# First-chunk scheduling of weight transposes, row units and gather DMAs in the raw-Bass DLRM kernel, with all weight transposes moved to the gram PSUM banks

A Trainium2 kernel in raw Bass, reviewed for correctness before it was run.

## The reference

~~~python
import numpy as np
import jax
import jax.numpy as jnp
def _softmax(x, axis=-1):
    return jax.nn.softmax(x, axis=axis)
def _gelu(x):
    return jax.nn.gelu(x, approximate=True)
def _silu(x):
    return jax.nn.silu(x)
def _sigmoid(x):
    return jax.nn.sigmoid(x)
def _layernorm(x, axis=-1, eps=1e-05):
    m = jnp.mean(x, axis=axis, keepdims=True)
    v = jnp.var(x, axis=axis, keepdims=True)
    return (x - m) / jnp.sqrt(v + eps)
def _scatter_add(tgt, idx, src, axis=0):
    return tgt.at[idx].add(src)
def _segment_sum(src, seg, n):
    return jax.ops.segment_sum(src, seg, n)
kernel_name = 'mk_rec_standalone_d1_rec_r8_69cc1f'
def setup_inputs(seed: int=0):
    np.random.seed(seed)
    _w = jnp.asarray
    def _rec_inputs():
        import jax
        import jax.numpy as jnp
        _rk = jax.random.key(seed)
        r_bottom_output = -0.000185639 + 0.999941 * jax.random.normal(jax.random.fold_in(_rk, 1), (2048, 27, 128), jnp.float32)
        r_bottom_mlp_output = -1.39393e-06 + 0.999914 * jax.random.normal(jax.random.fold_in(_rk, 2), (2048, 128), jnp.float32)
        return (r_bottom_output, r_bottom_mlp_output)
    r_bottom_output, r_bottom_mlp_output = _rec_inputs()
    def _L0_rec_setup():
        import jax, jax.numpy as jnp
        import numpy as np
        B, F, D = (4096, 27, 128)
        NUM_PAIRS = F * (F - 1) // 2
        NUM_INTER = D + NUM_PAIRS + 1
        MLP_SIZES = [1024, 1024, 512, 256]
        OUT_DIM = 1
        _TRIL_I, _TRIL_J = np.tril_indices(F, -1)
        def _interact(bottom_output, bottom_mlp_output):
            dots = jnp.einsum('bfd,bgd->bfg', bottom_output, bottom_output)
            pairs = dots[:, _TRIL_I, _TRIL_J]
            pad = jnp.zeros((bottom_mlp_output.shape[0], 1), bottom_mlp_output.dtype)
            return jnp.concatenate([bottom_mlp_output, pairs, pad], axis=1)
        key = jax.random.key(seed)
        ks = jax.random.split(key, 16)
        inp = {'bottom_output': jax.random.normal(ks[0], (B, F, D), jnp.float32), 'bottom_mlp_output': jax.random.normal(ks[1], (B, D), jnp.float32)}
        dims = [NUM_INTER] + MLP_SIZES
        k = 2
        for li in range(len(MLP_SIZES)):
            fan_in, fan_out = (dims[li], dims[li + 1])
            w = jax.random.normal(ks[k], (fan_out, fan_in), jnp.float32) / np.sqrt(fan_in)
            if li == 0:
                w = w.at[:, -1].set(0.0)
            inp[f'w{li}'] = w
            inp[f'b{li}'] = jnp.zeros((fan_out,), jnp.float32)
            k += 1
        inp['w_out'] = jax.random.normal(ks[k], (OUT_DIM, MLP_SIZES[-1]), jnp.float32) / np.sqrt(MLP_SIZES[-1])
        inp['b_out'] = jnp.zeros((OUT_DIM,), jnp.float32)
        return inp
    _L0_rec_all = _L0_rec_setup()
    _L0_rec_in = {k: v for k, v in _L0_rec_all.items() if k in ('w0', 'b0', 'w1', 'b1', 'w2', 'b2', 'w3', 'b3', 'w_out', 'b_out')}
    del _L0_rec_all
    return {'r_bottom_output': r_bottom_output, 'r_bottom_mlp_output': r_bottom_mlp_output, 'L0_rec_w0': _L0_rec_in['w0'], 'L0_rec_b0': _L0_rec_in['b0'], 'L0_rec_w1': _L0_rec_in['w1'], 'L0_rec_b1': _L0_rec_in['b1'], 'L0_rec_w2': _L0_rec_in['w2'], 'L0_rec_b2': _L0_rec_in['b2'], 'L0_rec_w3': _L0_rec_in['w3'], 'L0_rec_b3': _L0_rec_in['b3'], 'L0_rec_w_out': _L0_rec_in['w_out'], 'L0_rec_b_out': _L0_rec_in['b_out']}
def reference(r_bottom_output, r_bottom_mlp_output, L0_rec_w0, L0_rec_b0, L0_rec_w1, L0_rec_b1, L0_rec_w2, L0_rec_b2, L0_rec_w3, L0_rec_b3, L0_rec_w_out, L0_rec_b_out):
    import jax
    import jax.numpy as jnp
    def _L0_rec_ref(bottom_output, bottom_mlp_output, w0, b0, w1, b1, w2, b2, w3, b3, w_out, b_out):
        import jax, jax.numpy as jnp
        import numpy as np
        B, F, D = (4096, 27, 128)
        NUM_PAIRS = F * (F - 1) // 2
        NUM_INTER = D + NUM_PAIRS + 1
        MLP_SIZES = [1024, 1024, 512, 256]
        OUT_DIM = 1
        _TRIL_I, _TRIL_J = np.tril_indices(F, -1)
        def _interact(bottom_output, bottom_mlp_output):
            dots = jnp.einsum('bfd,bgd->bfg', bottom_output, bottom_output)
            pairs = dots[:, _TRIL_I, _TRIL_J]
            pad = jnp.zeros((bottom_mlp_output.shape[0], 1), bottom_mlp_output.dtype)
            return jnp.concatenate([bottom_mlp_output, pairs, pad], axis=1)
        x = _interact(bottom_output, bottom_mlp_output)
        for w, b in ((w0, b0), (w1, b1), (w2, b2), (w3, b3)):
            x = jax.nn.relu(x @ w.T + b)
        return x @ w_out.T + b_out
    y = _L0_rec_ref(r_bottom_output, r_bottom_mlp_output, L0_rec_w0, L0_rec_b0, L0_rec_w1, L0_rec_b1, L0_rec_w2, L0_rec_b2, L0_rec_w3, L0_rec_b3, L0_rec_w_out, L0_rec_b_out)
    return y
_drawn_inputs = setup_inputs
def setup_inputs(seed=0):
    import zlib
    import numpy as np
    out = dict(_drawn_inputs(seed))
    spreads = {'L0_rec_b0': (0.0, 0.8),
     'L0_rec_b1': (0.0, 0.8),
     'L0_rec_b2': (0.0, 0.761),
     'L0_rec_b3': (0.0, 0.678)}
    factors = {}
    for name, (base, spread) in spreads.items():
        noise = np.random.default_rng([zlib.crc32(name.encode()), seed]).standard_normal(out[name].shape)
        drawn = base * np.exp(spread * noise) if base else spread * noise
        out[name] = jnp.asarray(drawn.astype(out[name].dtype))
    for name, factor in factors.items():
        out[name] = (out[name] * factor).astype(out[name].dtype)
    return out
~~~

## The kernel before

This version passed the check below.

~~~python
from contextlib import ExitStack
import concourse.bass as bass
from concourse import mybir
F32 = mybir.dt.float32
F32R = mybir.dt.float32r
ALU = mybir.AluOpType
ACT = mybir.ActivationFunctionType
BATCH, FEATS, DIM = 2048, 27, 128
PAIRS = FEATS * (FEATS - 1) // 2
LAYERS = [(DIM + PAIRS + 1, 1024), (1024, 1024), (1024, 512), (512, 256)]
P = 128
CHUNK = 256
CHUNKS = BATCH // CHUNK
GROUP = 4
RUN = CHUNK // GROUP
GROUP_ROWS = GROUP * FEATS
QUAD = 32
UNIT_GROUPS = 4
UNIT_COLS = UNIT_GROUPS * GROUP_ROWS
UNITS = RUN // UNIT_GROUPS
ROWS_RING = 4
K_TILES = [-(-k // P) for k, _ in LAYERS]
M_TILES = [m // P for _, m in LAYERS]
TILE0 = [sum(K_TILES[j] * M_TILES[j] for j in range(n)) for n in range(5)]
K_LAST = LAYERS[0][0] - 3 * P
W0_GROUPS = TILE0[1] // 4
W_GROUPS = TILE0[4] // 4 + 1
W0_ALL, SMALL, W1_ALL = list(range(W0_GROUPS)), [W0_GROUPS], list(range(9, 25))
W2_ALL, W3_ALL = list(range(25, 33)), list(range(33, 35))
ORDER = W0_ALL + SMALL + W1_ALL + W2_ALL + W3_ALL
BEFORE_CHUNK, LATE_WEIGHTS = ORDER.index(W1_ALL[0]), ORDER.index(W2_ALL[0])
FIRST_SLOT = [sum(M_TILES[:n]) for n in range(4)]
SLOTS = sum(M_TILES)
LAST_LAYER = [(0, 0, 3), (1, 0, 2), (0, 3, 4), (1, 2, 4)]
ACC_RING, TURN_RING, GRAM_RING = 2, 2, 2
GRAM_BANKS = 2
XT_RING, XT_LAG = 4, 2
assert ACC_RING + TURN_RING + GRAM_RING * GRAM_BANKS == 8 and SLOTS % ACC_RING == 0
HOOK, FIRST_HOOK = 9, 6
GATHER_AFTER, LATE_FROM = 4, 4
FULL_ROWS = 112
EARLY_SLOTS = 8
ACT_QUADS = 3
OUT_UNIT = 2
def groups_for(layer, m):
    first = ORDER.index([W0_ALL, W1_ALL, W2_ALL, W3_ALL][layer][0])
    return first + (m + 1) * K_TILES[layer] // 4
def slot_of(layer, m):
    return FIRST_SLOT[layer] + m
def pair_pieces():
    out = []
    for a in range(1, FEATS):
        q, b = a * (a - 1) // 2, 0
        while b < a:
            n = min(a - b, P - (q + b) % P)
            out.append((a, b, n, q + b))
            b += n
    return out
PIECES = pair_pieces()
PIECES_OF = [sum(q // P == t for _, _, _, q in PIECES) for t in range(3)]
def unit_steps(n):
    steps, g = [], n - XT_LAG
    if n < UNITS:
        steps.append(("turn", n))
    if g >= 1:
        steps.append(("sum", g - 1))
    if g >= 0:
        steps.append(("gram", g))
    if g == UNITS - 1:
        steps.append(("sum", g))
    return steps
def first_steps():
    steps = []
    for u in range(UNITS + XT_LAG):
        steps += unit_steps(u)
    steps.append(("mlp",))
    for n in range(BEFORE_CHUNK):
        steps.append(("weights", n))
        if n == GATHER_AFTER:
            steps.append(("gather",))
    return steps + [("pairs",)]
def first_hooks():
    def groups(n0, n1):
        return [[("weights", n)] for n in range(n0, n1)]
    hooks, late = groups(BEFORE_CHUNK, LATE_WEIGHTS), groups(LATE_WEIGHTS, W_GROUPS)
    for u in range(UNITS + XT_LAG):
        hooks.append(unit_steps(u))
        if u >= LATE_FROM and late:
            hooks.append(late.pop(0))
    return hooks + late
def chunk_steps(gram, first=False):
    steps, done = [], 0
    hooks = first_hooks() if first else [unit_steps(u) for u in range(UNITS + XT_LAG)] if gram else []
    every = FIRST_HOOK if first else HOOK
    hooks.reverse()
    for layer in range(3):
        for m in range(M_TILES[layer]):
            if (layer, m) == (2, 2) and gram:
                assert not hooks
                steps.append(("mlp",))
            k = 0
            while k < K_TILES[layer]:
                n = K_TILES[layer] - k
                if layer < 2:
                    n = min(n, (every - done % every) // 3)
                steps.append(("mm", layer, m, k, k + n))
                k += n
                done += 3 * n
                if layer < 2 and done % every == 0 and hooks:
                    steps.extend(hooks.pop())
                if done == OUT_UNIT * every:
                    steps.append(("out",))
    if gram:
        steps.append(("pairs",))
    steps += [("mm", 3, m, k0, k1) for m, k0, k1 in LAST_LAYER]
    return steps
def dlrm_program(nc, x, x_mlp, w0, b0, w1, b1, w2, b2, w3, b3, w_out, b_out, y):
    weights = [w0, w1, w2, w3]
    biases = [b0, b1, b2, b3]
    with ExitStack() as ctx:
        def sb(name, shape, dt=F32):
            return ctx.enter_context(nc.sbuf_tensor(name, shape, dt))
        def sem(name):
            return ctx.enter_context(nc.semaphore(name))
        def shared(*specs):
            with ExitStack() as inner:
                return [inner.enter_context(nc.sbuf_tensor(n, s, F32)) for n, s in specs]
        w_hi = sb("w_hi", [P, TILE0[4] * P], F32R)
        w_raw, = shared(("w_raw", [P, TILE0[4] * P]))
        w_lo = sb("w_lo", [P, TILE0[4] * P], F32R)
        x0 = sb("x0", [P, 4, 2, CHUNK], F32R)
        pairs = sb("pairs", [P, 3, CHUNK])
        h_full = sb("h_full", [P, 2, CHUNK])
        h_a = sb("h_a", [P, 8, 2, CHUNK], F32R)
        early_rows, = shared(("early_rows", [P, EARLY_SLOTS, UNIT_GROUPS, DIM]))
        h_b = sb("h_b", [P, 8, 2, CHUNK], F32R)
        rows = sb("rows", [P, ROWS_RING, UNIT_GROUPS, DIM])
        mlp_rows = sb("mlp_rows", [P, 2, P])
        xt = sb("xt", [P, XT_RING, UNIT_GROUPS, 2, GROUP * QUAD], F32R)
        parts = sb("parts", [P, 2, 2, UNIT_GROUPS, QUAD])
        low_t = sb("low_t", [P, 2, UNIT_GROUPS, QUAD])
        grams = sb("grams", [P, FEATS, RUN])
        ident = sb("ident", [P, P])
        stage_small = sb("stage_small", [24, P])
        y_row = sb("y_row", [1, CHUNK])
        small_t = sb("small_t", [P, 24])
        ones = sb("ones", [P, 1], F32R)
        bout = sb("bout", [1, 1])
        acc = ctx.enter_context(nc.psum_tensor("acc", [P, ACC_RING, 512], F32))
        turned_ps = ctx.enter_context(nc.psum_tensor("turned_ps", [P, TURN_RING, 512], F32))
        gram_ps = ctx.enter_context(nc.psum_tensor("gram_ps", [P, GRAM_RING * GRAM_BANKS, 512], F32))
        small_loaded = sem("small_loaded")
        w0_loaded = [sem(f"w0_loaded{i}") for i in range(2)]
        w1_loaded = [sem(f"w1_loaded{i}") for i in range(4)]
        w2_loaded = [sem(f"w2_loaded{i}") for i in range(2)]
        w3_loaded = sem("w3_loaded")
        early_loaded = [sem(f"early_loaded{i}") for i in range(UNITS)]
        rows_loaded = [sem(f"rows_loaded{i}") for i in range(ROWS_RING)]
        mlp_loaded = sem("mlp_loaded")
        ident_ready = sem("ident_ready")
        pairs_zeroed = sem("pairs_zeroed")
        xt_zeroed = sem("xt_zeroed")
        parts_zeroed = sem("parts_zeroed")
        w_turned = sem("w_turned")
        w_hi_done = sem("w_hi_done")
        w_done = sem("w_done")
        turned = sem("turned")
        xt_hi_done = sem("xt_hi_done")
        xt_done = sem("xt_done")
        gram_done = sem("gram_done")
        parts_done = sem("parts_done")
        last_part_done = sem("last_part_done")
        low_turned = sem("low_turned")
        sum_done = sem("sum_done")
        grams_done = sem("grams_done")
        spilled = sem("spilled")
        gathered = [sem(f"gathered{t}") for t in range(3)]
        pairs_hi_done = sem("pairs_hi_done")
        pairs_done = sem("pairs_done")
        filled = sem("filled")
        drained = sem("drained")
        high_done = sem("high_done")
        split_done = sem("split_done")
        mlp_turned = sem("mlp_turned")
        mlp_hi_done = sem("mlp_hi_done")
        mlp_done = sem("mlp_done")
        weighted_done = sem("weighted_done")
        summed_hi_done = sem("summed_hi_done")
        summed_done = sem("summed_done")
        out_filled = sem("out_filled")
        out_drained = sem("out_drained")
        y_stored = sem("y_stored")
        x_view = x.rearrange("(c u j s) f d -> c u (s f) j d", u=UNITS, j=UNIT_GROUPS, s=GROUP)
        step_n, step_u, step_c = FEATS * DIM, UNIT_GROUPS * GROUP * FEATS * DIM, CHUNK * FEATS * DIM
        full_dims = [[DIM, FULL_ROWS], [GROUP * step_n, UNIT_GROUPS], [1, DIM]]
        x_full = bass.AP(x.tensor, 0, [[step_c, CHUNKS - 1], [step_u, UNITS]] + full_dims)
        mlp_view = x_mlp.rearrange("(c t p) d -> c p t d", t=2, p=P)
        y_view = y.rearrange("(c n) o -> c o n", n=CHUNK)
        blocks = nc.dram_tensor("blocks", (GROUP, FEATS, FEATS, RUN), F32).ap()
        pair_rows = blocks.rearrange("s f g r -> f g s r")
        def slot_count(c, slot):
            return c * SLOTS + slot + 1
        def acc_slot(slot):
            return acc[:, slot % ACC_RING, 0:CHUNK]
        mlp_bank = turned_ps[:, 0, 0:CHUNK]
        out_bank = turned_ps[0:1, OUT_UNIT % TURN_RING, 0:CHUNK]
        def in_tile(layer, k, part):
            kk = K_LAST if layer == 0 and k == 3 else P
            src = x0 if layer == 0 else h_b if layer == 2 else h_a
            return src[0:kk, k, part, :]
        def weight(part, layer, m, k):
            kk = K_LAST if layer == 0 and k == 3 else P
            t = TILE0[layer] + m * K_TILES[layer] + k
            return part[0:kk, t * P:(t + 1) * P]
        def weight_bank(n):
            if n >= LATE_WEIGHTS:
                return turned_ps[:, (LATE_FROM + n - LATE_WEIGHTS + 1) % TURN_RING, :]
            return gram_ps[:, n % (GRAM_RING * GRAM_BANKS), :]
        def raw_rows(n):
            k = 512 if n == 0 else LAYERS[n][0]
            return w_raw[:, TILE0[n] * P:TILE0[n + 1] * P].rearrange("p (m k) -> p m k", k=k)
        def xt_part(u, h):
            return xt[:, u % XT_RING, :, h, :].rearrange("p j (s f) -> p j s f", s=GROUP)[:, :, :, 0:FEATS]
        def turned_cols(u):
            return turned_ps[:, u % TURN_RING, 0:UNIT_COLS].rearrange("p (j s f) -> p j s f", s=GROUP, f=FEATS)
        def quad_of(s):
            return slice(QUAD * s, QUAD * s + FEATS)
        def gram_found(u, s):
            b = u % GRAM_RING * GRAM_BANKS
            return gram_ps[quad_of(s), b:b + GRAM_BANKS, :].rearrange("p a (b h n) -> p h (a b) n", h=2, n=P)[
                :, :, :, QUAD * s:QUAD * s + FEATS]
        def gather_piece(engine, a, b, n, q):
            dst = pairs[q % P:q % P + n, q // P, :].rearrange("p (s r) -> p s r", s=GROUP)
            engine.dma_start(dst, pair_rows[a, b:b + n]).then_inc(gathered[q // P], 16)
        def early_rows_of(u):
            if u < EARLY_SLOTS:
                return early_rows[:, u]
            u -= EARLY_SLOTS
            return rows[:, u] if u < ROWS_RING else early_rows[:, u - ROWS_RING]
        def tile_of_group(g):
            return 4 * (g if g < W0_GROUPS else g - 1)
        def cols(ap):
            return ap.rearrange("p (s i) -> p s i", s=GROUP)
        def by_sample(ap):
            return ap.rearrange("p (i s) -> p s i", s=GROUP)
        block = ctx.enter_context(nc.Block())
        @block.sync
        def _(sp):
            def load_early(u):
                if u >= EARLY_SLOTS + ROWS_RING:
                    sp.wait_ge(turned, u - EARLY_SLOTS - ROWS_RING + 1)
                sp.dma_start(early_rows_of(u)[0:FULL_ROWS], x_full[0, u]).then_inc(early_loaded[u], 16)
            def load_rows(d, u):
                if isinstance(d, int) and d == 1 and u < ROWS_RING:
                    sp.wait_ge(turned, EARLY_SLOTS + u + 1)
                else:
                    sp.wait_ge(turned, d * UNITS + u + 1 - ROWS_RING)
                r = u % ROWS_RING
                sp.dma_start(rows[0:GROUP_ROWS, r], x_view[d, u]).then_inc(rows_loaded[r], 16)
            def load_weights(layer, w, m0, m1, loaded):
                sp.dma_start(raw_rows(layer)[:, m0:m1, :],
                             w.rearrange("(m p) k -> p m k", p=P)[:, m0:m1, :]).then_inc(loaded, 16)
            def spill(d):
                sp.wait_ge(grams_done, d * UNITS + UNITS)
                for s in range(GROUP):
                    sp.dma_start(blocks[s], grams[quad_of(s)]).then_inc(spilled, 16)
            def gather(d, pieces=PIECES):
                sp.wait_ge(spilled, (d + 1) * GROUP * 16)
                if isinstance(d, int) and d == 0:
                    sp.wait_ge(pairs_zeroed, 1)
                for piece in pieces:
                    gather_piece(sp, *piece)
            def load_mlp(d):
                sp.dma_start(mlp_rows[:, :, :], mlp_view[d]).then_inc(mlp_loaded, 16)
            def store_y(c):
                sp.wait_ge(out_drained, c + 1)
                sp.dma_start(y_view[c], y_row[:, :]).then_inc(y_stored, 16)
            def chunk(c):
                sp.wait_ge(mlp_turned, c + 1)
                load_mlp(c + 1)
                for u in range(ROWS_RING, UNITS):
                    load_rows(c + 1, u)
                    if u == 7 and not (isinstance(c, int) and c == 0):
                        store_y(c - 1)
                spill(c + 1)
                gather(c + 1)
                if not (isinstance(c, int) and c == CHUNKS - 2):
                    for u in range(ROWS_RING):
                        load_rows(c + 2, u)
            w0_rows = w0.rearrange("(m p) k -> p m k", p=P)
            for u in range(10):
                load_early(u)
            for i in range(2):
                sp.dma_start(raw_rows(0)[:, 4 * i:4 * i + 4, 0:LAYERS[0][0]], w0_rows[:, 4 * i:4 * i + 4, :]).then_inc(w0_loaded[i], 16)
                load_early(10 + i)
            for u in range(12, UNITS):
                load_early(u)
            load_mlp(0)
            r = 0
            for b, m in zip(biases + [w_out], M_TILES + [2]):
                src = b.rearrange("o (m p) -> (o m) p", p=P) if b is w_out else b.rearrange("(m p) -> m p", p=P)
                sp.dma_start(stage_small[r:r + m, :], src).then_inc(small_loaded, 16)
                r += m
            sp.dma_start(bout[:, :], b_out.rearrange("(o n) -> o n", o=1)).then_inc(small_loaded, 16)
            for i in range(2):
                load_weights(1, w1, 2 * i, 2 * i + 2, w1_loaded[i])
            spill(0)
            gather(0, PIECES[0::2])
            for i in range(2, 4):
                load_weights(1, w1, 2 * i, 2 * i + 2, w1_loaded[i])
            for u in range(ROWS_RING):
                load_rows(1, u)
            for i in range(2):
                load_weights(2, w2, 2 * i, 2 * i + 2, w2_loaded[i])
            load_weights(3, w3, 0, 2, w3_loaded)
            chunk(0)
            with sp.Fori(1, CHUNKS - 2) as c:
                chunk(c)
            chunk(CHUNKS - 2)
            store_y(CHUNKS - 2)
            store_y(CHUNKS - 1)
            sp.wait_ge(y_stored, 16 * CHUNKS)
        @block.gpsimd
        def _(pool):
            nc.gpsimd.memset(ident[:], 0.0).then_inc(ident_ready, 1)
            pool.wait_ge(ident_ready, 1)
            nc.gpsimd.affine_select(out=ident[:], in_=ident[:], compare_op=ALU.not_equal, fill=1.0, base=0,
                                    pattern=[[-1, P]], channel_multiplier=1).then_inc(ident_ready, 1)
            nc.gpsimd.memset(pairs[:], 0.0).then_inc(pairs_zeroed, 1)
            def add_parts(d, u):
                n = d * UNITS + u + 1
                hh, hl = parts[:, u % 2, 0], parts[:, u % 2, 1]
                pool.wait_ge(parts_done, n)
                pool.wait_ge(last_part_done, n)
                nc.gpsimd.tensor_tensor(hh, hh, hl, ALU.add).then_inc(sum_done, 1)
                pool.wait_ge(sum_done, n)
                pool.wait_ge(low_turned, n)
                if not (isinstance(d, int) and d == 0) and u == 0:
                    pool.wait_ge(spilled, d * GROUP * 16)
                nc.gpsimd.tensor_tensor(
                    grams[:, :, u * UNIT_GROUPS:(u + 1) * UNIT_GROUPS].rearrange("p g j -> p j g"),
                    parts[:, u % 2, 0, :, 0:FEATS], low_t[:, u % 2, :, 0:FEATS], ALU.add).then_inc(grams_done, 1)
            def chunk(d):
                for u in range(UNITS):
                    add_parts(d, u)
            chunk(0)
            chunk(1)
            with pool.Fori(2, CHUNKS) as d:
                chunk(d)
        @block.tensor
        def _(pe):
            def turn_weights(n):
                g, bank, ring = ORDER[n], weight_bank(n), GRAM_RING * GRAM_BANKS
                if n == 0:
                    pe.wait_ge(parts_done, UNITS)
                    pe.wait_ge(last_part_done, UNITS)
                elif ring <= n < LATE_WEIGHTS:
                    pe.wait_ge(w_done, n + 1 - ring)
                elif n >= LATE_WEIGHTS:
                    pe.wait_ge(xt_done, UNITS + LATE_FROM + n - LATE_WEIGHTS)
                if g == W0_GROUPS:
                    pe.wait_ge(small_loaded, 6 * 16)
                    last = nc.tensor.transpose(bank[:, 0:24], stage_small[0:24, :], ident[0:24, 0:24])
                    last.then_inc(w_turned, 1)
                    return
                if g < W0_GROUPS:
                    layer, m, part = 0, g, 0
                    if g % 4 == 0:
                        pe.wait_ge(w0_loaded[g // 4], 16)
                else:
                    row, part = (g - W0_GROUPS - 1) // 2, (g - W0_GROUPS - 1) % 2
                    if row < 8:
                        layer, m, loaded = 1, row, w1_loaded[row // 2]
                    elif row < 12:
                        layer, m, loaded = 2, row - 8, w2_loaded[(row - 8) // 2]
                    else:
                        layer, m, part, loaded = 3, g - W3_ALL[0], 0, w3_loaded
                    if part == 0:
                        pe.wait_ge(loaded, 16)
                src = raw_rows(layer)[:, m, :]
                for k in range(4):
                    kk = K_LAST if layer == 0 and k == 3 else P
                    at = (4 * part + k) * P
                    last = nc.tensor.transpose(bank[0:kk, k * P:(k + 1) * P], src[:, at:at + kk], ident[:])
                last.then_inc(w_turned, 1)
            def turn_rows(u, src):
                for j in range(UNIT_GROUPS):
                    last = nc.tensor.transpose(turned_ps[:, u % TURN_RING, j * GROUP_ROWS:(j + 1) * GROUP_ROWS],
                                               src[0:GROUP_ROWS, j, :], ident[0:GROUP_ROWS, 0:GROUP_ROWS])
                last.then_inc(turned, 1)
            def turn_early(u):
                pe.wait_ge(early_loaded[u], 16)
                if u >= TURN_RING:
                    pe.wait_ge(xt_done, u + 1 - TURN_RING)
                turn_rows(u, early_rows_of(u))
            def turn(d, u):
                r = u % ROWS_RING
                pe.wait_ge(rows_loaded[r], ((d - 1) * (UNITS // ROWS_RING) + u // ROWS_RING + 1) * 16)
                pe.wait_ge(xt_done, d * UNITS + u + 1 - TURN_RING)
                if isinstance(d, int) and d == 1 and LATE_FROM < u <= LATE_FROM + W_GROUPS - LATE_WEIGHTS:
                    pe.wait_ge(w_done, LATE_WEIGHTS + u - LATE_FROM)
                if u == 0:
                    pe.wait_ge(mlp_done, d)
                if u == OUT_UNIT and not (isinstance(d, int) and d < 2):
                    pe.wait_ge(out_drained, d - 1)
                turn_rows(u, rows[:, r])
            def gram(d, u):
                pe.wait_ge(xt_done, d * UNITS + u + 1)
                if isinstance(d, int) and d == 0 and u < GRAM_RING:
                    if u == 0:
                        pe.wait_ge(xt_zeroed, 1)
                else:
                    pe.wait_ge(parts_done, d * UNITS + u + 1 - GRAM_RING)
                    pe.wait_ge(last_part_done, d * UNITS + u + 1 - GRAM_RING)
                if isinstance(d, int) and d == 1 and u == 0:
                    pe.wait_ge(w_done, LATE_WEIGHTS)
                for j in range(UNIT_GROUPS):
                    at = j % 2 * 2 * P
                    last = nc.tensor.matmul(gram_ps[:, u % GRAM_RING * GRAM_BANKS + j // 2, at:at + 2 * P], xt[:, u % XT_RING, j, 0],
                                            xt[:, u % XT_RING, j].rearrange("p h n -> p (h n)"), start=True, stop=True)
                last.then_inc(gram_done, 1)
            def turn_mlp(d):
                pe.wait_ge(mlp_loaded, (d + 1) * 16)
                pe.wait_ge(xt_done, (d + 1) * UNITS)
                for t in range(2):
                    last = nc.tensor.transpose(mlp_bank[:, t * P:(t + 1) * P], mlp_rows[:, t, :], ident[:])
                last.then_inc(mlp_turned, 1)
            def products(c, layer, m, k0, k1):
                slot = slot_of(layer, m)
                if k0 == 0:
                    if isinstance(c, int) and c == 0:
                        pe.wait_ge(w_done, groups_for(layer, m))
                    if not (isinstance(c, int) and c == 0 and slot < ACC_RING):
                        pe.wait_ge(drained, slot_count(c, slot) - ACC_RING)
                for k in range(k0, k1):
                    if layer == 0 and m == 0:
                        if k == 0:
                            pe.wait_ge(mlp_done, c + 1)
                        else:
                            pe.wait_ge(pairs_done, c * 3 + k)
                    if layer > 0 and m == 0:
                        pe.wait_ge(split_done, slot_count(c, slot_of(layer - 1, k)))
                    for n, (wp, xp) in enumerate(((w_hi, 0), (w_hi, 1), (w_lo, 0))):
                        last = nc.tensor.matmul(acc_slot(slot), weight(wp, layer, m, k), in_tile(layer, k, xp),
                                                start=(k == 0 and n == 0), stop=(k == K_TILES[layer] - 1 and n == 2))
                if k1 == K_TILES[layer]:
                    last.then_inc(filled, 1)
            def out_row(c):
                last_units = isinstance(c, int) and c >= CHUNKS - 2
                pe.wait_ge(xt_done, CHUNKS * UNITS if last_units else (c + 2) * UNITS + OUT_UNIT - TURN_RING + 1)
                pe.wait_ge(summed_done, c + 1)
                for part in range(2):
                    last = nc.tensor.matmul(out_bank, ones[:], h_a[:, 4, part, :], start=(part == 0), stop=(part == 1))
                last.then_inc(out_filled, 1)
            def chunk(c):
                ends = isinstance(c, int) and c == CHUNKS - 1
                for step in chunk_steps(not ends, isinstance(c, int) and c == 0):
                    if step[0] == "mm":
                        products(c, *step[1:])
                    elif step[0] == "turn":
                        turn(c + 1, step[1])
                    elif step[0] == "gram":
                        gram(c + 1, step[1])
                    elif step[0] == "weights":
                        turn_weights(step[1])
                    elif step[0] == "out" and not (isinstance(c, int) and c == 0):
                        out_row(c - 1)
                    elif step[0] == "mlp":
                        turn_mlp(c + 1)
            pe.wait_ge(ident_ready, 2)
            for step in first_steps():
                if step[0] == "turn":
                    turn_early(step[1])
                elif step[0] == "gram":
                    gram(0, step[1])
                elif step[0] == "weights":
                    turn_weights(step[1])
                elif step[0] == "mlp":
                    turn_mlp(0)
            chunk(0)
            with pe.Fori(1, CHUNKS - 1) as c:
                chunk(c)
            chunk(CHUNKS - 1)
            out_row(CHUNKS - 1)
        @block.scalar
        def _(act):
            def weights_hi(n):
                g, bank = ORDER[n], weight_bank(n)
                act.wait_ge(w_turned, n + 1)
                t = tile_of_group(g)
                if g == W0_GROUPS:
                    last = nc.scalar.activation(small_t[:], bank[:, 0:24], ACT.Copy)
                elif g < W0_GROUPS:
                    nc.scalar.activation(w_hi[:, t * P:(t + 3) * P], bank[:, 0:3 * P], ACT.Copy)
                    last = nc.scalar.activation(w_hi[0:K_LAST, (t + 3) * P:(t + 4) * P],
                                                bank[0:K_LAST, 3 * P:4 * P], ACT.Copy)
                else:
                    last = nc.scalar.activation(w_hi[:, t * P:(t + 4) * P], bank, ACT.Copy)
                last.then_inc(w_hi_done, 1)
            def turned_hi(d, u):
                act.wait_ge(turned, d * UNITS + u + 1)
                if not (isinstance(d, int) and d == 0 and u < XT_RING):
                    act.wait_ge(gram_done, d * UNITS + u + 1 - XT_RING)
                nc.scalar.activation(xt_part(u, 0), turned_cols(u), ACT.Copy).then_inc(xt_hi_done, 1)
            def gram_parts(d, u):
                act.wait_ge(gram_done, d * UNITS + u + 1)
                if not (isinstance(d, int) and d == 0 and u < 2):
                    act.wait_ge(grams_done, d * UNITS + u - 1)
                else:
                    act.wait_ge(parts_zeroed, 1)
                for s in range(ACT_QUADS):
                    last = nc.scalar.activation(parts[quad_of(s), u % 2, :, :, 0:FEATS], gram_found(u, s), ACT.Copy)
                last.then_inc(parts_done, 1)
            def drain(c, layer, m):
                slot = slot_of(layer, m)
                act.wait_ge(filled, slot_count(c, slot))
                if isinstance(c, int) and c == 0 and slot == 0:
                    act.wait_ge(w_hi_done, BEFORE_CHUNK)
                if not (isinstance(c, int) and c == 0 and slot < 2):
                    act.wait_ge(split_done, slot_count(c, slot) - 2)
                nc.scalar.activation(h_full[:, slot % 2, :], acc_slot(slot), ACT.Relu,
                                     bias=small_t[:, slot:slot + 1]).then_inc(drained, 1)
            def mlp_hi(d):
                act.wait_ge(mlp_turned, d + 1)
                nc.scalar.activation(cols(x0[:, 0, 0, :]), by_sample(mlp_bank), ACT.Copy).then_inc(mlp_hi_done, 1)
            def pairs_hi(d):
                for t in range(3):
                    act.wait_ge(gathered[t], (d + 1) * 16 * PIECES_OF[t])
                    nc.scalar.activation(x0[:, 1 + t, 0, :], pairs[:, t, :], ACT.Copy).then_inc(pairs_hi_done, 1)
            def out_row(c):
                act.wait_ge(out_filled, c + 1)
                if not (isinstance(c, int) and c == 0):
                    act.wait_ge(y_stored, c * 16)
                nc.scalar.activation(by_sample(y_row[:, :]), cols(out_bank), ACT.Identity,
                                     bias=bout[:, :]).then_inc(out_drained, 1)
            def chunk(c):
                ends = isinstance(c, int) and c == CHUNKS - 1
                for step in chunk_steps(not ends, isinstance(c, int) and c == 0):
                    if step[0] == "mm":
                        _, layer, m, _, k1 = step
                        if k1 == K_TILES[layer]:
                            drain(c, layer, m)
                    elif step[0] == "turn":
                        turned_hi(c + 1, step[1])
                    elif step[0] == "gram":
                        gram_parts(c + 1, step[1])
                    elif step[0] == "weights":
                        weights_hi(step[1])
                    elif step[0] == "mlp":
                        mlp_hi(c + 1)
                    elif step[0] == "pairs":
                        pairs_hi(c + 1)
                    elif step[0] == "out" and not (isinstance(c, int) and c == 0):
                        out_row(c - 1)
            for step in first_steps():
                if step[0] == "turn":
                    turned_hi(0, step[1])
                elif step[0] == "gram":
                    gram_parts(0, step[1])
                elif step[0] == "gather":
                    act.wait_ge(spilled, GROUP * 16)
                    act.wait_ge(pairs_zeroed, 1)
                    for piece in PIECES[1::2]:
                        gather_piece(nc.scalar, *piece)
                elif step[0] == "weights":
                    weights_hi(step[1])
                elif step[0] == "mlp":
                    mlp_hi(0)
                elif step[0] == "pairs":
                    pairs_hi(0)
            chunk(0)
            with act.Fori(1, CHUNKS - 1) as c:
                chunk(c)
            chunk(CHUNKS - 1)
            out_row(CHUNKS - 1)
        @block.vector
        def _(dve):
            def weights_lo(n):
                g, bank = ORDER[n], weight_bank(n)
                dve.wait_ge(w_hi_done, n + 1)
                t = tile_of_group(g)
                if g == W0_GROUPS:
                    last = nc.vector.tensor_scalar(ones[:], ident[:, 0:1], 0.0, 1.0, ALU.mult, ALU.add)
                elif g < W0_GROUPS:
                    a, b = t * P, (t + 3) * P
                    nc.vector.tensor_tensor(w_lo[:, a:b], bank[:, 0:3 * P], w_hi[:, a:b].bitcast(F32), ALU.subtract)
                    a, b = b, b + P
                    last = nc.vector.tensor_tensor(w_lo[0:K_LAST, a:b], bank[0:K_LAST, 3 * P:4 * P],
                                                   w_hi[0:K_LAST, a:b].bitcast(F32), ALU.subtract)
                else:
                    a, b = t * P, (t + 4) * P
                    last = nc.vector.tensor_tensor(w_lo[:, a:b], bank, w_hi[:, a:b].bitcast(F32), ALU.subtract)
                last.then_inc(w_done, 1)
            def turned_lo(d, u):
                dve.wait_ge(xt_hi_done, d * UNITS + u + 1)
                nc.vector.tensor_tensor(xt_part(u, 1), turned_cols(u), xt_part(u, 0).bitcast(F32),
                                        ALU.subtract).then_inc(xt_done, 1)
            def last_part(d, u):
                dve.wait_ge(gram_done, d * UNITS + u + 1)
                if not (isinstance(d, int) and d == 0 and u < 2):
                    dve.wait_ge(grams_done, d * UNITS + u - 1)
                else:
                    dve.wait_ge(parts_zeroed, 1)
                for s in range(ACT_QUADS, GROUP):
                    last = nc.vector.tensor_copy(parts[quad_of(s), u % 2, :, :, 0:FEATS], gram_found(u, s))
                last.then_inc(last_part_done, 1)
            def turn_low(d, u):
                n = d * UNITS + u + 1
                dve.wait_ge(parts_done, n)
                dve.wait_ge(last_part_done, n)
                if not (isinstance(d, int) and d == 0 and u < 2):
                    dve.wait_ge(grams_done, n - 2)
                if u == 0 and not (isinstance(d, int) and d < 2):
                    dve.wait_ge(summed_done, d - 1)
                nc.vector.transpose(low_t[:, u % 2].rearrange("p j g -> p (j g)"),
                                    parts[:, u % 2, 1].rearrange("p j g -> p (j g)")).then_inc(low_turned, 1)
            def split(c, layer, m):
                slot, h = slot_of(layer, m), h_b if layer == 1 else h_a
                full, high, low = h_full[:, slot % 2, :], h[:, m, 0, :], h[:, m, 1, :]
                dve.wait_ge(drained, slot_count(c, slot))
                nc.vector.tensor_copy(high, full).then_inc(high_done, 1)
                dve.wait_ge(high_done, c * FIRST_SLOT[3] + slot + 1)
                nc.vector.tensor_tensor(low, full, high.bitcast(F32), ALU.subtract).then_inc(split_done, 1)
            def weigh(c, m):
                slot = slot_of(3, m)
                weighted = low_t.rearrange("p r j g -> p (r j g)")
                full, w = h_full[:, slot % 2, :], small_t[:, SLOTS + m:SLOTS + m + 1]
                dve.wait_ge(drained, slot_count(c, slot))
                if m == 0:
                    ends = isinstance(c, int) and c == CHUNKS - 1
                    dve.wait_ge(grams_done, (c + (1 if ends else 2)) * UNITS)
                    nc.vector.tensor_scalar(weighted, full, w, None, ALU.mult).then_inc(split_done, 1)
                    return
                dve.wait_ge(split_done, slot_count(c, slot) - 1)
                nc.vector.scalar_tensor_tensor(weighted, full, w, weighted, ALU.mult,
                                               ALU.add).then_inc(split_done, 1)
                dve.wait_ge(split_done, slot_count(c, slot))
                nc.vector.tensor_copy(h_a[:, 4, 0, :], weighted).then_inc(summed_hi_done, 1)
                dve.wait_ge(summed_hi_done, c + 1)
                nc.vector.tensor_tensor(h_a[:, 4, 1, :], weighted, h_a[:, 4, 0, :].bitcast(F32),
                                        ALU.subtract).then_inc(summed_done, 1)
            def mlp_lo(d):
                dve.wait_ge(mlp_hi_done, d + 1)
                nc.vector.tensor_tensor(cols(x0[:, 0, 1, :]), by_sample(mlp_bank), cols(x0[:, 0, 0, :].bitcast(F32)),
                                        ALU.subtract).then_inc(mlp_done, 1)
            def pairs_lo(d):
                for t in range(3):
                    dve.wait_ge(pairs_hi_done, d * 3 + t + 1)
                    nc.vector.tensor_tensor(x0[:, 1 + t, 1, :], pairs[:, t, :], x0[:, 1 + t, 0, :].bitcast(F32),
                                            ALU.subtract).then_inc(pairs_done, 1)
            def chunk(c):
                ends = isinstance(c, int) and c == CHUNKS - 1
                for step in chunk_steps(not ends, isinstance(c, int) and c == 0):
                    if step[0] == "mm":
                        _, layer, m, _, k1 = step
                        if k1 == K_TILES[layer]:
                            if layer < 3:
                                split(c, layer, m)
                            else:
                                weigh(c, m)
                    elif step[0] == "turn":
                        turned_lo(c + 1, step[1])
                    elif step[0] == "gram":
                        last_part(c + 1, step[1])
                    elif step[0] == "sum":
                        turn_low(c + 1, step[1])
                    elif step[0] == "weights":
                        weights_lo(step[1])
                    elif step[0] == "mlp":
                        mlp_lo(c + 1)
                    elif step[0] == "pairs":
                        pairs_lo(c + 1)
            nc.vector.memset(xt[:].bitcast(F32).rearrange("p r j h (s f) -> p (r j h s) f", f=QUAD)[:, :, FEATS:],
                             0.0).then_inc(xt_zeroed, 1)
            nc.vector.memset(parts[:], 0.0).then_inc(parts_zeroed, 1)
            for step in first_steps():
                if step[0] == "turn":
                    turned_lo(0, step[1])
                elif step[0] == "gram":
                    last_part(0, step[1])
                elif step[0] == "sum":
                    turn_low(0, step[1])
                elif step[0] == "weights":
                    weights_lo(step[1])
                elif step[0] == "mlp":
                    mlp_lo(0)
                elif step[0] == "pairs":
                    pairs_lo(0)
            chunk(0)
            with dve.Fori(1, CHUNKS - 1) as c:
                chunk(c)
            chunk(CHUNKS - 1)
_INS = ['r_bottom_output', 'r_bottom_mlp_output', 'L0_rec_w0', 'L0_rec_b0', 'L0_rec_w1', 'L0_rec_b1', 'L0_rec_w2',
        'L0_rec_b2', 'L0_rec_w3', 'L0_rec_b3', 'L0_rec_w_out', 'L0_rec_b_out']
_OUTS = [((2048, 1), 'float32')]
def kernel(**inputs):
    import numpy as _np
    import concourse.bacc as _bacc
    from concourse import mybir as _mybir
    from concourse.bass_utils import run_bass_kernel_spmd as _run
    nc = _bacc.Bacc("TRN2", target_bir_lowering=False, num_devices=1, dynamic_dma_scratch_size=2048)
    arrays, args = {}, []
    for name in _INS:
        a = _np.ascontiguousarray(inputs[name])
        arrays[f"in_{name}_dram"] = a
        args.append(nc.dram_tensor(f"in_{name}_dram", a.shape, _mybir.dt.from_np(a.dtype), kind="ExternalInput").ap())
    for i, (shape, dtype) in enumerate(_OUTS):
        dt = _mybir.dt.from_np(_np.dtype(dtype))
        args.append(nc.dram_tensor(f"out_{i}_dram", shape, dt, kind="ExternalOutput").ap())
    dlrm_program(nc, *args)
    r = _run(nc, [arrays], core_ids=[0])
    return r.results[0]["out_0_dram"]
~~~

## The change

The first chunk carries extra work: the transposes of the layer 1, 2 and 3 weights, plus the row units of the next chunk. The change spreads this work over explicit hook positions, so that the row units start while layer 1 weights are still being turned and the layer 2 and 3 weights come last. All weight groups now go through the four gram banks, which takes the late ones off the two turn banks and removes the waits that sharing required. The initial gather is split about 4:3 between the sync and scalar queues, and most of the layer 1 weight load is issued before the first spill.

~~~diff
--- before.py
+++ after.py
@@ -36,9 +36,9 @@
 GRAM_BANKS = 2
 XT_RING, XT_LAG = 4, 2
 assert ACC_RING + TURN_RING + GRAM_RING * GRAM_BANKS == 8 and SLOTS % ACC_RING == 0
 HOOK, FIRST_HOOK = 9, 6
-GATHER_AFTER, LATE_FROM = 4, 4
+GATHER_AFTER, FIRST_UNIT, LATE_HOOK = 6, 8, 38
 FULL_ROWS = 112
 EARLY_SLOTS = 8
 ACT_QUADS = 3
 OUT_UNIT = 2
@@ -79,16 +79,18 @@
         if n == GATHER_AFTER:
             steps.append(("gather",))
     return steps + [("pairs",)]
 def first_hooks():
-    def groups(n0, n1):
-        return [[("weights", n)] for n in range(n0, n1)]
-    hooks, late = groups(BEFORE_CHUNK, LATE_WEIGHTS), groups(LATE_WEIGHTS, W_GROUPS)
-    for u in range(UNITS + XT_LAG):
-        hooks.append(unit_steps(u))
-        if u >= LATE_FROM and late:
-            hooks.append(late.pop(0))
-    return hooks + late
+    places = [FIRST_UNIT + 2 * i for i in range(4)] + [FIRST_UNIT + 8 + 3 * i // 2 for i in range(UNITS + XT_LAG - 4)]
+    hooks = [[] for _ in range(LATE_HOOK + W_GROUPS - LATE_WEIGHTS)]
+    for n in range(BEFORE_CHUNK, LATE_WEIGHTS):
+        hooks[n - BEFORE_CHUNK].append(("weights", n))
+    for u, place in enumerate(places):
+        hooks[place] += unit_steps(u)
+    for n in range(LATE_WEIGHTS, W_GROUPS):
+        hooks[LATE_HOOK + n - LATE_WEIGHTS].append(("weights", n))
+    assert places[-1] < LATE_HOOK
+    return hooks
 def chunk_steps(gram, first=False):
     steps, done = [], 0
     hooks = first_hooks() if first else [unit_steps(u) for u in range(UNITS + XT_LAG)] if gram else []
     every = FIRST_HOOK if first else HOOK
@@ -212,10 +214,8 @@
             kk = K_LAST if layer == 0 and k == 3 else P
             t = TILE0[layer] + m * K_TILES[layer] + k
             return part[0:kk, t * P:(t + 1) * P]
         def weight_bank(n):
-            if n >= LATE_WEIGHTS:
-                return turned_ps[:, (LATE_FROM + n - LATE_WEIGHTS + 1) % TURN_RING, :]
             return gram_ps[:, n % (GRAM_RING * GRAM_BANKS), :]
         def raw_rows(n):
             k = 512 if n == 0 else LAYERS[n][0]
             return w_raw[:, TILE0[n] * P:TILE0[n + 1] * P].rearrange("p (m k) -> p m k", k=k)
@@ -301,14 +301,13 @@
                 src = b.rearrange("o (m p) -> (o m) p", p=P) if b is w_out else b.rearrange("(m p) -> m p", p=P)
                 sp.dma_start(stage_small[r:r + m, :], src).then_inc(small_loaded, 16)
                 r += m
             sp.dma_start(bout[:, :], b_out.rearrange("(o n) -> o n", o=1)).then_inc(small_loaded, 16)
-            for i in range(2):
+            for i in range(3):
                 load_weights(1, w1, 2 * i, 2 * i + 2, w1_loaded[i])
             spill(0)
-            gather(0, PIECES[0::2])
-            for i in range(2, 4):
-                load_weights(1, w1, 2 * i, 2 * i + 2, w1_loaded[i])
+            load_weights(1, w1, 6, 8, w1_loaded[3])
+            gather(0, [piece for i, piece in enumerate(PIECES) if i % 7 not in (1, 3, 5)])
             for u in range(ROWS_RING):
                 load_rows(1, u)
             for i in range(2):
                 load_weights(2, w2, 2 * i, 2 * i + 2, w2_loaded[i])
@@ -355,10 +354,13 @@
                     pe.wait_ge(parts_done, UNITS)
                     pe.wait_ge(last_part_done, UNITS)
                 elif ring <= n < LATE_WEIGHTS:
                     pe.wait_ge(w_done, n + 1 - ring)
-                elif n >= LATE_WEIGHTS:
-                    pe.wait_ge(xt_done, UNITS + LATE_FROM + n - LATE_WEIGHTS)
+                elif n == LATE_WEIGHTS:
+                    pe.wait_ge(parts_done, 2 * UNITS)
+                    pe.wait_ge(last_part_done, 2 * UNITS)
+                elif n >= LATE_WEIGHTS + ring:
+                    pe.wait_ge(w_done, n + 1 - ring)
                 if g == W0_GROUPS:
                     pe.wait_ge(small_loaded, 6 * 16)
                     last = nc.tensor.transpose(bank[:, 0:24], stage_small[0:24, :], ident[0:24, 0:24])
                     last.then_inc(w_turned, 1)
@@ -396,10 +398,8 @@
             def turn(d, u):
                 r = u % ROWS_RING
                 pe.wait_ge(rows_loaded[r], ((d - 1) * (UNITS // ROWS_RING) + u // ROWS_RING + 1) * 16)
                 pe.wait_ge(xt_done, d * UNITS + u + 1 - TURN_RING)
-                if isinstance(d, int) and d == 1 and LATE_FROM < u <= LATE_FROM + W_GROUPS - LATE_WEIGHTS:
-                    pe.wait_ge(w_done, LATE_WEIGHTS + u - LATE_FROM)
                 if u == 0:
                     pe.wait_ge(mlp_done, d)
                 if u == OUT_UNIT and not (isinstance(d, int) and d < 2):
                     pe.wait_ge(out_drained, d - 1)
@@ -559,9 +559,9 @@
                     gram_parts(0, step[1])
                 elif step[0] == "gather":
                     act.wait_ge(spilled, GROUP * 16)
                     act.wait_ge(pairs_zeroed, 1)
-                    for piece in PIECES[1::2]:
+                    for piece in [piece for i, piece in enumerate(PIECES) if i % 7 in (1, 3, 5)]:
                         gather_piece(nc.scalar, *piece)
                 elif step[0] == "weights":
                     weights_hi(step[1])
                 elif step[0] == "mlp":
~~~

## The check

The check is the build for the chip, then a run in the instruction-level simulator with its race detector on. The run must end, and the outputs must be finite and agree with the reference within bounds. The ways it can end:

A. it passes
B. a data race: two accesses to the same memory (SBUF, PSUM or DRAM) that nothing orders, a PSUM bank conflict among them
C. a semaphore race: a wait that different increments can meet, or an increment or clear that is not ordered with a wait and can change what the wait sees
D. deadlock or hang: instructions wait on each other for ever, whether the build finds the cycle, the simulator stops, or the run times out
E. NaN or inf turns up in an output or on the way
F. wrong values: finite, but they differ from the reference by more than the check allows
G. a read of memory that was never written or still holds another tile's data, or an access out of bounds
H. the build refuses the kernel: no space, an operand or instruction that the hardware rules do not allow, or a check of the builder such as low-precision accumulation
I. the chip stops the program with an error

## The review, before the run

**Hook table.** The constants give `BEFORE_CHUNK` = 9, `LATE_WEIGHTS` = 25, `W_GROUPS` = 35 and `UNITS` = 16. The list has 38 + 10 = 48 entries. Layers 0 and 1 issue 96 + 192 = 288 matmuls, and 288 / 6 = 48 hooks, so `assert not hooks` holds.

- Weights 9..24 sit in hooks 0..15.
- `places` is 8, 10, 12, 14, 16, 17, 19, 20, and so on up to 35.
- Weights 25..34 sit in hooks 38..47.

**Least trusted place: `gram(1, 0)` against the remaining layer 1 weights.** The old list put all sixteen weight hooks ahead of every unit. The new one overlaps them from hook 8. `unit_steps(2)` yields `("turn", 2)` and `("gram", 0)`, and its place is hook 12. That hook therefore holds weights 21, turn 2, gram 0.

`gram` is untouched and still contains, for `d == 1 and u == 0`, `pe.wait_ge(w_done, LATE_WEIGHTS)`, which is `w_done >= 25`. The vector engine raises `w_done` once per weight group. When PE reaches this wait it has issued groups 0..21, so `w_done` can reach at most 22. Groups 22, 23 and 24 are in hooks 13, 14 and 15, later in PE's own in-order stream. PE waits for work that only PE can start.

`d` is the Python integer 1 here, because `chunk(0)` is called outside the `Fori`, so the branch is emitted. PE stops after 78 matmuls, inside layer 0, m = 6.

The other engines then stop in turn:
- ACT waits in `gram_parts(1, 0)` for `gram_done >= 17`.
- DVE waits in `last_part(1, 0)` for the same value.
- Pool waits for `parts_done >= 17`.
- SP waits in `load_rows(1, 7)` for `turned >= 20`, while `turned` is 19.

No engine can release another.

**Does anything fail earlier?**
- Weights 9..21 use bank `n % 4` and wait for `w_done >= n - 3`, so each waits for its bank's previous reader. Group 0 still waits for `parts_done` and `last_part_done` >= 16.
- Turns 0..2 of d = 1 need `xt_done` >= 15, 16, 17 and their row loads, and all of these arrive. `mlp_done` covers bank 0 of `turned_ps`.
- The gather split uses `i % 7 in (1, 3, 5)` and its exact complement. Every piece is issued once, and `gathered[t]` still totals 16 * `PIECES_OF[t]`.
- `GATHER_AFTER` = 6 makes ACT wait for `spilled >= 64`. That depends on `grams_done >= 16`, which the earlier unit steps provide, so there is no cycle.
- `w_raw` shares bytes with `w_lo`. Each `weights_lo` overwrites only its own group's raw tiles, after `w_turned` and `w_hi_done`. Loading w1 rows 0..5 earlier touches tiles 32..79, which nothing uses yet.
- The load of w1 rows 6 and 7 follows `spill(0)` and precedes the gather. `w1_loaded[3]` still guards it.

**Later places, not reached.**
- Relaxing the gram wait alone would not be enough. Weight 24 at hook 15 uses bank 0, which `gram(1, 0)` wrote at hook 12. Its only bank wait is `w_done >= 21`, so nothing would order it after the readers of that gram.
- Weight 23 in bank 3 precedes `gram(1, 1)`, which writes banks 2 and 3 in the same hook 14. Without the gram wait, nothing there would hold the gram for that weight's readers.
- The late groups are sound. Group 25 waits for `parts_done` and `last_part_done` >= 32, and `gram(1, 15)` is at hook 35. Groups 29 and up wait for `w_done`. Layers 2 and 3 wait for up to 35 through `groups_for`, which also clears the banks before chunk 1's grams.

**Numerics, shapes, dtypes.** The arithmetic is unchanged. A full bank is 512 fp32, which fits four 128-column transposes.

Chances: A 2%, B 4%, C 1%, D 91%, E 0.5%, F 0.5%, G 0.5%, H 0.5%, I 0%.

Forecast: D

## The result

The version deadlocked.

~~~text
DeadlockException: Deadlock detected!
simulate(): machine quiescent with 33 timeline(s) still parked — deadlock:
  core 0 I-1236: parked on DeviceAcquire { device: Engine { engine: PE, component: WAIT_STAGE }, role: OTHER, parts: DeviceParts { mask: 65535, mode: 0 } }
  core 0 I-1236: parked on SemWait { wait: SyncWait { sync_type: semaphore, id: 137, ant_name: Some("w_done"), wait_mode: sem_ge_imm, wait_value: Some(25), wait_reg: None }, receive_overhead_ns: 29 }
  core 0 I-1237: parked on DeviceAcquire { device: Engine { engine: PE, component: WAIT_STAGE }, role: OTHER, parts: DeviceParts { mask: 65535, mode: 0 } }
  core 0 I-1238: parked on DeviceAcquire { device: Engine { engine: PE, component: WAIT_STAGE }, role: OTHER, parts: DeviceParts { mask: 65535, mode: 0 } }
  core 0 I-1239: parked on DeviceAcquire { device: Engine { engine: PE, component: WAIT_STAGE }, role: OTHER, parts: DeviceParts { mask: 65535, mode: 0 } }
  core 0 I-1240: parked on DeviceAcquire { device: Engine { engine: PE, component: WAIT_STAGE }, role: OTHER, parts: DeviceParts { mask: 65535, mode: 0 } }
  core 0 I-1241: parked on DeviceAcquire { device: Engine { engine: PE, component: WAIT_STAGE }, role: OTHER, parts: DeviceParts { mask: 65535, mode: 0 } }
  core 0 I-1242: parked on DeviceAcquire { device: Engine { engine: PE, component: WAIT_STAGE }, role: OTHER, parts: DeviceParts { mask: 65535, mode: 0 } }
  core 0 I-1243: parked on DeviceAcquire { device: Engine { engine: PE, component: WAIT_STAGE }, role: OTHER, parts: DeviceParts { mask: 65535, mode: 0 } }
  core 0 I-128: parked on SemWait { wait: SyncWait { sync_type: semaphore, id: 138, ant_name: Some("turned"), wait_mode: sem_ge_imm, wait_value: Some(20), wait_reg: None }, receive_overhead_ns: 0 }
  core 0 I-3357: parked on SemWait { wait: SyncWait { sync_type: semaphore, id: 141, ant_name: Some("gram_done"), wait_mode: sem_ge_imm, wait_value: 
~~~

## The repair

A later version passed the same check. Against the failing version:

~~~diff
--- before.py
+++ after.py
@@ -37,7 +37,7 @@
 XT_RING, XT_LAG = 4, 2
 assert ACC_RING + TURN_RING + GRAM_RING * GRAM_BANKS == 8 and SLOTS % ACC_RING == 0
 HOOK, FIRST_HOOK = 9, 6
-GATHER_AFTER, FIRST_UNIT, LATE_HOOK = 6, 8, 38
+GATHER_AFTER, FIRST_UNIT, LATE_HOOK = 6, 12, 38
 FULL_ROWS = 112
 EARLY_SLOTS = 8
 ACT_QUADS = 3
@@ -80,7 +80,7 @@
             steps.append(("gather",))
     return steps + [("pairs",)]
 def first_hooks():
-    places = [FIRST_UNIT + 2 * i for i in range(4)] + [FIRST_UNIT + 8 + 3 * i // 2 for i in range(UNITS + XT_LAG - 4)]
+    places = [FIRST_UNIT + 2 * i for i in range(4)] + [FIRST_UNIT + 8 + 4 * i // 3 for i in range(UNITS + XT_LAG - 4)]
     hooks = [[] for _ in range(LATE_HOOK + W_GROUPS - LATE_WEIGHTS)]
     for n in range(BEFORE_CHUNK, LATE_WEIGHTS):
         hooks[n - BEFORE_CHUNK].append(("weights", n))
~~~

## Which parts matter

Each of these was run through the same check:

- only the part of the repair at lines 40 to 40 (from `GATHER_AFTER, FIRST_UNIT, LATE_HOOK = 6, 8, 38`) of the failing version: was refused by the build ("AssertionError:  /   line 480, in _: chunk(0) /   line 457, in chunk: for step in chunk_steps(not ends, isinstance(c, int) and c == 0):")
- only the part of the repair at lines 83 to 83 (from `places = [FIRST_UNIT + 2 * i for i in range(4)] + [FIRST_UNIT + 8 + 3 `) of the failing version: deadlocked, as before

## Why

**The fault.** The cause is the meeting of two places: the new hook table and a wait that the change left alone. In `gram`, for `d == 1 and u == 0`, PE executes `pe.wait_ge(w_done, LATE_WEIGHTS)`, where `LATE_WEIGHTS` is 25. In the version before, `first_hooks` put all sixteen groups 9..24 ahead of every unit, so PE had issued groups 0..24 before it reached that wait.

The change sets `FIRST_UNIT` to 8 and computes `places`, which gives 8, 10, 12, 14, and so on. For n from 9 to 24, group n sits in hook n − 9, and such a hook lists its weights before its unit steps. `unit_steps(2)` is turn 2 and gram 0, so hook 12 holds weights 21, turn 2, gram 0.

**Order in PE's stream.** The waiter, `gram(1, 0)`, stands in hook 12. Groups 22, 23 and 24, which must be turned before `w_done` can reach 25, stand in hooks 13, 14 and 15 of the same stream. PE has issued groups 0..21, and `weights_lo` raises `w_done` once per group, so the count stops at 22. PE waits for work that it alone can start, further down its own program.

**The message.** It shows `w_done` awaited at 25. `products(0, 1, 7)` also waits for 25, through `groups_for`. The parked wait on `turned` for 20 rules it out: `turned` has 16 from the early units plus turns 0..2, so turn 3 (hook 14, still in layer 0) has not completed. A wait for 20 is also what `load_rows(1, 7)` on the sync queue computes: 16 + 7 + 1 − 4. The value of the `gram_done` wait is cut off. It fits `gram_parts(1, 0)` or `last_part(1, 0)`, which want 17.

**The repair.** `FIRST_UNIT` = 12 removes the cycle. Gram 0 moves to hook 16, after group 24 in hook 15, so 25 becomes reachable. The wait also protects the gram banks, and it stays, so this is a cure and not a silenced check.

The `4 * i // 3` line does not cure it alone: gram 0 stays in hook 12, and that run deadlocked as before. It is needed beside the first line. With `3 * i // 2` and `FIRST_UNIT` 12, the last place is 12 + 8 + 19 = 39, and `assert places[-1] < LATE_HOOK` (38) fails, which explains the refused build. With 4/3 the last place is 37. That assertion guards a real order: group 25 in hook 38 waits for `parts_done` >= 32, which needs `gram(1, 15)`, the last unit's gram.

By arithmetic, gram 0 must be in hook 15 or later, so `FIRST_UNIT` >= 11. The old spacing allows at most 10. No value of that constant alone works (other values not run).

**Not involved.** The gather split, `GATHER_AFTER`, the w1 load order, the new `weight_bank` and the new late-group waits stay as they are in the version that passes.

**Not settled.** The cut message does not list every parked instruction, and it does not name the engine of I-128 or I-3357. Lowering the gram wait instead was not run. By the code it would leave group 24 and `gram(1, 0)` both in bank 0, with no wait for the gram's readers.

## On a chip

It would hang on a chip as well: the awaited transposes come later in PE's program, and the Trainium skill's "TensorE: Matmul & The Clock Gate" page says that matmuls, of which transposes are a mode, stay in program order. Its "Debugging Trainium Hangs" page lists an unsatisfiable set of semaphore waits as a cause of hangs. No chip run is shown.

## The review in hindsight

The review was right on cause and letter. The deciding step was placing the unchanged wait inside the new table: "That hook therefore holds weights 21, turn 2, gram 0", followed by the count that `w_done` can reach at most 22 while groups 22 to 24 stand in hooks 13 to 15. It also checked that the `d == 1` branch is really emitted, since `chunk(0)` passes a Python integer.

Its prediction that the sync queue would stop with "`turned >= 20`, while `turned` is 19" agrees with the parked wait on `turned` for 20.

Its note that relaxing the gram wait alone would leave the banks unordered is consistent with the repair, which moves the units later and keeps the wait. It did not list the other wait for `w_done` >= 25, in `products(0, 1, 7)`, but nothing depended on that, since PE reaches the gram first.

## What to carry to other kernels

When a schedule table is reordered, list every wait inside the moved steps, including those the diff does not touch, and find where the same engine issues the work that satisfies each one. A wait whose count is completed only by later entries of the same in-order stream can never be met. Count the semaphore's largest reachable value at the waiter and compare it with the threshold. When moving one end of such a table, check the far end too: here the repair changed the first place and the spacing together, and neither line alone passed.
